# A change to a kernel

A Trainium2 kernel in raw Bass. Each change is traced through the code before it is run; then its result is given, and at the end why.

## The inputs

From the reference program:

~~~python
kernel_name = 'mk_sandwich_d1_jaxref_r8_c51f67'
~~~

The reference program's inputs, by name, type and shape:

~~~text
L0_attn_hidden_states: float32 [1, 1024, 256]
L0_attn_q_a_w: float32 [192, 256]
L0_attn_q_a_ln_w: float32 [192]
L0_attn_q_b_w: float32 [3072, 192]
L0_attn_kv_a_w: float32 [1088, 256]
L0_attn_kv_a_ln_w: float32 [64]
L0_attn_kv_b_w: float32 [4096, 64]
L0_attn_o_w: float32 [256, 2048]
L0_attn_sp_q_w: float32 [256, 256]
L0_attn_sp_k_w: float32 [256, 256]
L0_attn_sp_v_w: float32 [256, 256]
L0_attn_sp_o_w: float32 [256, 256]
L0_attn_gate_w: float32 [2, 256]
L0_attn_gate_b: float32 [2]
L0_ffn_up_kernel: float32 [256, 1024]
L0_ffn_up_bias: float32 [1024]
L0_ffn_down_kernel: float32 [1024, 256]
L0_ffn_down_bias: float32 [256]
~~~

## The kernel

This version passes the check below. Parts that the changes do not touch are left out, as marked.

~~~python
from contextlib import ExitStack
import numpy as np
import concourse.bass as bass
from concourse import mybir
F32 = mybir.dt.float32
F32R = mybir.dt.float32r
I32 = mybir.dt.int32
ALU = mybir.AluOpType
ACT = mybir.ActivationFunctionType
AX = mybir.AxisListType.X
P = 128
S, HID = 1024, 256
H, NOPE, ROPE, DV = 16, 128, 64, 128
DQ = NOPE + ROPE
QR, LAT = 192, 64
PH, PD = 16, 16
F = 1024
NT = S // P
NK = HID // P
NP = H // 2
HALF = 512
W1 = QR + LAT + 2
# ... lines 23 to 29 stand in the diff
    jobs += [("kpT", 1, 0), ("spqk", 1, 0), ("spqk", 1, 1), ("kpT", 1, 1), ("spqk", 0, 0), ("spT", 2)]
    jobs += [("pe0T", 0), ("pe1T", 0), ("lat0", 0), ("lat1", 0), ("cT", 0), ("qm0T", 0), ("qm1T", 0)]
    jobs += [("pe0T", 1), ("pe1T", 1), ("lat0", 1), ("lat1", 1), ("cT", 1), ("qm0T", 1), ("qm1T", 1)]
    index = {j: n for n, j in enumerate(jobs)}
    split = ("spqk", "cT", "qm0T", "qm1T")
    act_jobs = [("w1T", 0), ("w1T", 1), ("xT", 0, 0), ("xT", 1, 0), ("spT", 0), ("xT", 1, 1), ("spT", 1), ("kpT", 0, 1),
                ("spT", 2), ("pe1T", 0), ("lat1", 0), ("pe1T", 1), ("lat1", 1)]
    by_act = [j in act_jobs for j in jobs]
# ... lines 38 to 58 stand in the diff
        stats = sb("stats", [P, NT, 6])
        mv = sb("mv", [P, NT, 2])
# ... lines 61 to 68 left out
        ident, cpair, gates, xT, wst = g["ident"], g["cpair"], g["gates"], g["ctx67"], g["wst"]
        spT = pattern_weights(g)
        s_x = [sem(f"x_in{i}") for i in range(2)]
        s_ident, s_const, s_w1, s_sp, s_spv, s_kpe, s_wpe, s_wqn, s_ln = (
# ... lines 73 to 77 left out
        pe_job = sem("pe_job")
# ... lines 79 to 81 left out
        xh_ready = sem("xh_ready")
        xl_ready = sem("xl_ready")
        lstat = sem("lstat")
        laggr = sem("laggr")
        ssq_ready = sem("ssq_ready")
# ... lines 87 to 92 stand in the diff
        pool_own = sem("pool_own")
        logits = sem("logits")
        gexp = sem("gexp")
        def evacuated(eng, n):
# ... lines 97 to 100 left out
        def half_of(i):
            return slice(i * HALF, (i + 1) * HALF)
        def sp_stage(job):
# ... lines 104 to 112 stand in the diff
            sp.dma_start(ident[:, :], a["consts"][:, 0:P]).then_inc(s_ident, 16)
            sp.dma_start(qa_nat[:, :, :], a["q_a_w"].rearrange("(m p) n -> p m n", p=96)).then_inc(s_w1, 16)
            sp.dma_start(lora_nat[:, :], a["kv_a_w"][0:LAT, :]).then_inc(s_w1, 16)
# ... lines 116 to 118 left out
            sp.dma_start(kpe_nat[:, :, :],
                         a["kv_a_w"][LAT:LAT + H * ROPE, :].rearrange("(n p) k -> p n k", p=P)).then_inc(s_kpe, 16)
            heads = a["q_b_w"].rearrange("(h d) r -> d h r", d=DQ)
            for h in range(2):
                rows = heads[NOPE:DQ].rearrange("d (n two) r -> d n two r", two=2)[:, :, h, :]
                at = slice(64 * h, 64 * h + 64)
# ... lines 125 to 127 left out
            sp.dma_start(lnkv[:, :], a["kv_a_ln_w"].rearrange("(a n) -> a n", a=1).broadcast_to((P, LAT))).then_inc(s_ln, 16)
            sp.dma_start(gate_b[:, :], a["gate_b"].rearrange("(a n) -> a n", a=1).broadcast_to((P, 2))).then_inc(s_ln, 16)
            sp.dma_start(wk[:, :, :], a["kv_b_w"].rearrange("(h d) l -> d h l", d=NOPE + DV)[0:NOPE]).then_inc(s_wqn, 16)
            sp.dma_start(wqn[:, :, :], heads[0:NOPE]).then_inc(s_wqn, 16)
            sp.dma_start(sp_nat[:, 2, :, :], a["sp_v_w"].rearrange("(m p) n -> p m n", p=P)).then_inc(s_spv, 16)
            sp.dma_start(g["cos"][:, :], a["rope"][0]).then_inc(s_const, 16)
            sp.dma_start(g["sin"][:, :], a["rope"][1]).then_inc(s_const, 16)
            for job in jobs:
                if job[0] == "spqk":
                    w, h = job[1:]
                    evacuated(sp, index[job])
                    for lo, t in enumerate(sp_stage(job)):
                        sp.dma_start(d["spqk"][w, lo, 0:P, half_of(h)], t.bitcast(F32)).then_inc(sp_stored, 16)
                elif job[0] == "lat1":
                    q = job[1]
                    n = slice(4 * q + (q == 0), 4 * q + 4)
# ... lines 144 to 154 stand in the diff
                ins.then_inc(pool_own, 1)
                pool.wait_ge(pool_own, own[0])
            link(pool.memset(g["mhalf"][:, :], -0.5))
            for q in range(2):
                four = slice(4 * q, 4 * q + 4)
                pool.wait_ge(aggr, 4 * q + 4)
                link(pool.tensor_scalar(rstd[:, four], mv[:, four, 1], 1e-5, None, ALU.add))
                pool.tensor_tensor(rstd[:, four], rstd[:, four], g["mhalf"][:, 0:4], ALU.pow).then_inc(rstd_ready, 1)
            for q in range(2):
                four = slice(4 * q, 4 * q + 4)
                pool.wait_ge(laggr, 4 * q + 4)
                link(pool.tensor_tensor(rms[:, 1, four], lmv[:, four, 0], lmv[:, four, 0], ALU.mult))
                link(pool.tensor_tensor(rms[:, 1, four], rms[:, 1, four], lmv[:, four, 1], ALU.add))
                pool.wait_ge(ssq_ready, 4 * q + 4)
                link(pool.tensor_scalar(rms[:, :, four], rms[:, :, four], 1e-6, None, ALU.add))
                pool.tensor_tensor(rms[:, :, four], rms[:, :, four],
                                   g["mhalf"][:, 0:8].rearrange("p (a b) -> p a b", a=2), ALU.pow).then_inc(rms_ready, 1)
                if q == 0:
                    evacuated(pool, index[("xT", 1, 1)])
# ... lines 174 to 181 stand in the diff
                    k, m = src.shape[0], src.shape[1]
                    mm = pe.transpose(bank[n % 8][0:m, at:at + k], src, ident[0:k, 0:k])
                    at += k
                mm.then_inc(pe_job, 1)
            pe.wait_ge(s_ident, 16)
            for n, job in enumerate(jobs):
                kind, out = job[0], bank[n % 8]
                if n >= 8:
                    evacuated(pe, n - 8)
# ... lines 191 to 194 left out
                elif kind == "w1T":
                    k = slice(job[1] * P, (job[1] + 1) * P)
                    pe.wait_ge(s_w1, 48)
                    transposes(n, [qa_nat[:, 0, k], qa_nat[:, 1, k], lora_nat[:, k], gate_nat[:, k]])
                elif kind == "proj1":
# ... lines 200 to 203 left out
                    mm.then_inc(pe_job, 1)
# ... lines 205 to 219 left out
                elif kind == "lat0":
# ... lines 221 to 224 left out
                    mm.then_inc(pe_job, 1)
                elif kind == "lat1":
# ... lines 227 to 232 left out
                    mm.then_inc(pe_job, 1)
                elif kind == "spqk":
# ... lines 235 to 239 left out
                    mm.then_inc(pe_job, 1)
# ... lines 241 to 247 left out
        def plain(n):
            job = jobs[n]
            kind, out = job[0], bank[n % 8]
            if kind == "xT":
                return xT[:, job[1], half_of(job[2])], out[:, :]
            if kind == "w1T":
                return w1T[:, job[1], :], out[:, 0:W1]
            if kind == "proj1":
                return m1[:, job[1], :], out[:, 0:W1]
# ... lines 257 to 260 left out
            return wall[:, 4 * q:4 * q + 4, c, :], out[:, :].rearrange("p (n j) -> p n j", j=P)
        def hi_of(job):
# ... lines 263 to 270 stand in the diff
                    act.activation(hi_of(job), bank[n % 8][:, :], ACT.Copy).then_inc(hi_ready, 1)
                elif by_act[n]:
                    act.wait_ge(pe_job, n + 1)
                    act.activation(*plain(n), ACT.Copy).then_inc(ev_act, 1)
                if job[0] == "proj1":
                    t = job[1]
                    evacuated(act, n)
                    if t:
                        act.wait_ge(ssq_ready, t)
                    act.activation(junk[:, :], m1[:, t, 0:QR], ACT.Square, scale=float(QR) ** -0.5,
                                   accum_out=rms[:, 0, t:t + 1]).then_inc(ssq_ready, 1)
                if job in (("proj1", 3), ("proj1", 7)):
                    k = job[1] // 4
                    evacuated(act, index[("xT", k, 1)])
                    act.activation(g["xh"][:, k, :], xT[:, k, :], ACT.Copy).then_inc(xh_ready, 1)
                if job == ("spqk", 0, 0):
                    act.wait_ge(logits, 1)
                    act.activation(gl[:, :, :], gl[:, :, :], ACT.Exp).then_inc(gexp, 1)
                if job == ("lat1", 0):
# ... lines 290 to 297 stand in the diff
                ins.then_inc(dve_own, 1)
                dve.wait_ge(dve_own, own[0])
# ... lines 300 to 307 left out
            for q in range(2):
                dve.wait_ge(rstd_ready, q + 1)
                for t in range(4 * q, 4 * q + 4):
                    dve.tensor_scalar(xn[:, t, :], xn[:, t, :], mv[:, t, 0:1], rstd[:, t:t + 1],
                                      ALU.subtract, ALU.mult).then_inc(xn_ready, 1)
            def normalise(q):
# ... lines 314 to 320 left out
                for t in range(4 * q, 4 * q + 4):
                    ins = dve.scalar_tensor_tensor(m1[:, t, 0:QR], m1[:, t, 0:QR], rms[:, 0, t:t + 1],
# ... lines 323 to 325 left out
                dve.tensor_copy(m1[:, four, QR:256], m1[:, four, P:QR]).then_inc(norm_ready, 1)
            for n, job in enumerate(jobs):
                kind = job[0]
                if kind in split:
# ... lines 330 to 332 left out
                    if kind == "qm1T":
                        dve.tensor_tensor(hi[64:P, :], src[64:P, :], hi[64:P, :].bitcast(F32),
                                          ALU.subtract).then_inc(ev_dve, 1)
                    else:
                        lo = (sp_stage(job)[1] if kind == "spqk" else
                              g["kyl" if kind == "cT" else "qm0l"][:, half_of(job[1])])
                        dve.tensor_tensor(lo, src[:, :], hi.bitcast(F32), ALU.subtract).then_inc(ev_dve, 1)
                elif not by_act[n]:
                    dve.wait_ge(pe_job, n + 1)
                    dve.tensor_copy(*plain(n)).then_inc(ev_dve, 1)
                if kind == "proj1" and job[1] % 4 == 3:
                    q = job[1] // 4
                    evacuated(dve, n)
                    for t in range(4 * q, 4 * q + 4):
                        dve.bn_stats(lstats[:, t, :], m1[:, t, QR:QR + LAT]).then_inc(lstat, 1)
# ... lines 348 to 350 left out
                    if q:
                        dve.wait_ge(s_ln, 48)
                        link(dve.tensor_tensor(gl[:, :, :], m1[:, :, 256:258],
                                               gate_b[:, :].unsqueeze(1).broadcast_to((P, NT, 2)), ALU.add))
                        link(dve.tensor_reduce(gmax[:, :], gl[:, :, :], AX, ALU.max))
                        dve.tensor_tensor(gl[:, :, :], gl[:, :, :], gmax[:, :].unsqueeze(2).broadcast_to((P, NT, 2)),
                                          ALU.subtract).then_inc(logits, 1)
                if job == ("spqk", 0, 0):
                    normalise(0)
                if job == ("lat0", 0):
                    normalise(1)
                    dve.wait_ge(gexp, 1)
                    link(dve.tensor_reduce(gsum[:, :], gl[:, :, :], AX, ALU.add))
                    link(dve.reciprocal(gsum[:, :], gsum[:, :]))
                    link(dve.tensor_tensor(gates[:, :, :], gl[:, :, :], gsum[:, :].unsqueeze(2).broadcast_to((P, NT, 2)),
# ... lines 366 to 380 stand in the diff
QPLAN = {1: {13: 1, 14: 1, 15: 2}, 2: {0: 1, 1: 1, 13: 1, 14: 1, 15: 2}, 3: {0: 1, 1: 2, 13: 1, 14: 1, 15: 2},
# ... lines 382 to 386 left out
    return 2 if v == NP else QPLAN.get(v, {}).get(s, 0)
# ... lines 388 to 407 stand in the diff
    steps = UNIT_STEP if v else UNIT_FIRST
    return {at: u for u, at in steps.items()}.get(p) if v < NP else None
def x_steps(v):
    if v == 0:
        return FIRST
    steps, pm = [], 0
    for s in range(16):
# ... lines 415 to 417 left out
        if v < NP:
            step += [("pm", pm + i) for i in range(min(PM_STEP[s], 1))]
        if v <= NP:
            step.append(("M", s))
        if v < NP:
            step += [("pm", pm + i) for i in range(1, PM_STEP[s])]
            pm += PM_STEP[s]
# ... lines 425 to 432 left out
        if v >= 2 and s == 1:
            step.append(("S", 1))
        if v <= NP and s == 9:
# ... lines 436 to 442 stand in the diff
    x_index = {}
# ... lines 444 to 447 left out
    x_tiles = [(t[0], t[1:]) for t in x_index]
# ... lines 449 to 460 stand in the diff
        raw, rot, rc = g["raw"], g["rot"], g["rc"]
        em = g["em"]
        ep = sb("ep", [P, 8, HALF])
        acc = sb("acc", [P, 2, HALF])
        pq = sb("pq", [P, 2, 2, HALF], F32R)
        with nc.sbuf_tensor("pk_f", [P, 2, 2, S], F32) as pk_f:
            pass
        pk = sb("pk", [P, 2, 2, S], F32R)
# ... lines 469 to 471 left out
        mr = sb("mr", [P, S], F32R)
# ... lines 473 to 476 left out
        ctxr = sb("ctxr", [P, HALF])
        sums = sb("sums", [P, HALF])
# ... lines 479 to 492 left out
        oT = ep[:, :, :].rearrange("p a b -> p (a b)").rearrange("p (h n) -> p h n", n=HID)
# ... lines 494 to 508 left out
        x_ready = sem("x_ready")
# ... lines 510 to 551 left out
        sign_in = sem("sign_in")
        ffn_stored = sem("ffn_stored")
# ... lines 554 to 560 stand in the diff
        QUANTIZE, SIGN = QSTEPS + 2, 15
        NBACK = 4 + 1 + 4 * PDIRECT + DIRECT
        LAST = ORDER[3]
        def x_bank(v, tile):
            return xb[x_index[(v, *tile)] % NX]
# ... lines 566 to 577 left out
        def order_of(v, u):
            return 4 * v + ORDER.index(u)
        def half_of(i):
# ... lines 581 to 591 stand in the diff
                            lo = int(slot == (2 if w == 0 else 1))
                            src = d["spqk"][w, lo, 64 * quad:64 * quad + 64, cols].rearrange(
                                "(t j p) n -> j p t n", j=2, p=PD)[j]
                            at = 64 * j + PD * slot
                            sp.dma_start(to[at:at + PD, b, :, :].bitcast(F32), src).then_inc(stack_in[b], 16)
# ... lines 597 to 599 left out
            def load_weights(v):
                if v > 1:
                    sp.wait_ge(w_lo, v - 1)
                sp.dma_start(wraw[:, :, :].rearrange("p c j -> p (c j)"), d["wst"][v]).then_inc(wraw_in, 16)
            def load_minus_one(b):
                sp.wait_ge(sel_set, 3)
                for j in range(2):
                    row = 64 * j + 3 * PD
                    sp.dma_start(pk[row:row + 1, b, :, :].rearrange("p t (c n) -> p (t c) n", n=P).bitcast(F32),
                                 sel[64 * j:64 * j + 1, :].bitcast(F32).unsqueeze(1).broadcast_to((1, 2 * S // P, P))
                                 ).then_inc(neg_in[b], 16)
            def store_pattern(i):
                w, m, h = SK[i]
                x_emptied(sp, 0, ("sk", i))
# ... lines 614 to 636 stand in the diff
                                 vf.rearrange("p (t n) -> p t n", n=HID)[:, :, 64 * q:64 * q + 64]).then_inc(vstored, 16)
# ... lines 638 to 643 stand in the diff
                    at = 64 * (hh % 2) + 3 * PD
                    sp.dma_start(pq[at:at + 1, v % 2, hh // 2, :].rearrange("o (p t) -> o p t", t=4).bitcast(F32),
                                 msp[:, hh, :].bitcast(F32)).then_inc(mrow_in, 16)
            def main_rows(pair, q):
                if pair == 0 and q == 0:
                    sp.wait_ge(zeroed, 1)
                sp.wait_ge(mm_ready, 2 * pair + q + 1)
                for h in range(2):
                    sp.dma_start(mr[64 * h:64 * h + 1, half_of(q)].rearrange("o (p t) -> o p t", t=4).bitcast(F32),
                                 ms[:, q, h, :].bitcast(F32)).then_inc(mr_in[q], 16)
            def turn(v, u):
                n = order_of(v, u)
                sp.wait_ge(raw_ready, n + 1)
                if n >= 2:
                    sp.wait_ge(roped, n - 1)
                for b in range(4):
                    o = b ^ 1
                    sp.dma_start(rot[32 * b:32 * b + 32, n % 2, :], raw[32 * o:32 * o + 32, n % 2, :]).then_inc(turned[n % 2], 16)
# ... lines 662 to 712 left out
            def load_weights_back():
                for j in range(4):
                    sp.dma_start((rot if j < 2 else rc)[:, j % 2, :], d["vo"][j]).then_inc(ctx_back, 16)
# ... lines 716 to 735 left out
                        sp.dma_start(context_tile(g, pair)[:, half_of(half)], d["ctx"][pair, :, half_of(half)]
                                     ).then_inc(ctx_back, 16)
# ... lines 738 to 741 left out
            for v in slots:
# ... lines 743 to 780 left out
                if 2 <= v <= NP:
                    sp.wait_ge(ctx_ready, 2 * (v - 2) + 2)
                    sp.dma_start(d["ctx"][v - 2, :, HALF:S], ctxr[:, :]).then_inc(ctx_stored, 16)
# ... lines 784 to 802 left out
                if v == NP + 1:
# ... lines 804 to 810 stand in the diff
                if v == 0:
                    for j in range(4):
                        x_emptied(sp, 0, ("vo", j))
                        sp.dma_start(d["vo"][j], vo_out[j][:, :]).then_inc(vo_stored, 16)
# ... lines 815 to 822 stand in the diff
            pool.memset(sel[:, :].bitcast(F32), 0.0).then_inc(sel_set, 1)
# ... lines 824 to 827 left out
            def rope(v, u):
                n = order_of(v, u)
                pool.wait_ge(turned[n % 2], 64 * (n // 2 + 1))
                pool.tensor_tensor(rot[:, n % 2, :], rot[:, n % 2, :], g["sin"][:, half_of(u % 2)],
# ... lines 832 to 838 left out
            def rope_lo_of(v, u):
# ... lines 840 to 843 left out
                pool.tensor_tensor(lo[:, v % 2, half], rc[:, n % 2, :], hi[:, v % 2, half].bitcast(F32),
                                   ALU.subtract).then_inc(rope_lo, 1)
            def add(it, s):
# ... lines 847 to 851 left out
                if kt == 1:
                    if q == 1:
                        x_wait(pool, it + 1, ("S", 0))
                    elif it >= 1:
                        x_wait(pool, it + 1, ("S", 1))
                    else:
                        x_wait(pool, 0, ("vo", 3))
                    before = em[:, j - 2:j, :]
                else:
                    pool.wait_ge(added, adds(it, q, kt - 1))
                    before = acc[:, :, :]
                pool.tensor_tensor(acc[:, :, :], before, em[:, j:j + 2, :], ALU.add).then_inc(added, 1)
            for v in slots:
                for s in range(NS):
# ... lines 866 to 869 left out
                    if s and 1 <= v <= NP:
# ... lines 871 to 878 stand in the diff
                    act.wait_ge(turned[n % 2], 64 * (n // 2))
# ... lines 880 to 883 left out
                if u < 2:
                    act.activation(qyh[:, v % 2, half_of(u)], tile[:, 1, :], ACT.Copy).then_inc(lat_hi, 1)
            def x_tile(v, tile):
                kind, i = tile
                if kind in ("pm", "mm"):
                    return
                x_wait(act, v, tile)
                src = x_bank(v, tile)
# ... lines 892 to 897 stand in the diff
                elif kind == "sv":
                    act.activation(vf[:, half_of(i)], src[:, 0, :], ACT.Copy).then_inc(x_act, 1)
# ... lines 900 to 913 left out
                elif kind == "oT":
                    to = oT[:, 2 * i:2 * i + 2, :] if i < 8 else g["spoT"][:, :, :]
# ... lines 916 to 933 left out
            for v in slots:
                it = v - 1
                for s in range(NS):
# ... lines 937 to 954 left out
                    if weights_at(v, s):
# ... lines 956 to 969 stand in the diff
                    dve.tensor_tensor(qyl[:, v % 2, half], tile[:, 1, :], qyh[:, v % 2, half].bitcast(F32),
                                      ALU.subtract).then_inc(x_dve, 1)
                else:
                    dve.tensor_tensor(rc[:, n % 2, :], tile[:, 0, :], g["cos"][:, half], ALU.mult).then_inc(x_dve, 1)
            def x_tile(v, tile):
# ... lines 975 to 977 left out
                if kind == "sk":
                    hi, lo = sk_out[i]
                    dve.wait_ge(sk_hi, i + 1)
                    dve.tensor_tensor(lo, x_bank(v, tile)[:, 0, :], hi.bitcast(F32), ALU.subtract).then_inc(x_dve, 1)
                if kind not in ("pm", "mm"):
# ... lines 983 to 985 left out
                if kind == "pm":
# ... lines 987 to 1034 left out
            def link(ins):
                links[0] += 1
                ins.then_inc(q_own, 1)
# ... lines 1038 to 1040 left out
            def quantize(c, step):
# ... lines 1042 to 1092 left out
                elif step == 17:
                    if c == 1:
                        x_wait(dve, NP - 1, ("P", LAST))
                    link(dve.tensor_copy([quantized, g["xh"][:, 1, :], g["xl"][:, 0, :], g["xl"][:, 1, :]][c], absolute))
            q_step = 0
            for v in slots:
                for s in range(NS):
# ... lines 1100 to 1102 left out
                    if weights_at(v, s):
                        dve.wait_ge(w_hi, v + 1)
                        dve.tensor_tensor(wst[:, (v + 1) % 2, 6:12, :].rearrange("p c j -> p (c j)"),
                                          wraw[:, :, :].rearrange("p c j -> p (c j)"),
                                          wst[:, (v + 1) % 2, 0:6, :].rearrange("p c j -> p (c j)").bitcast(F32),
                                          ALU.subtract).then_inc(w_lo, 1)
                    for _ in range(quantized_at(v, s)):
# ... lines 1110 to 1117 stand in the diff
                return mm
            def paired(out, pairs, rows):
                for n, (w, x) in enumerate(pairs):
                    for h in range(2):
                        at = slice(64 * h, 64 * h + rows)
                        mm = pe.matmul(out[:, h, :], w[at, :], x[at, :], start=(n == 0), stop=(n == len(pairs) - 1))
                return mm
            def main_scores(it, s, out):
                q, kt, b = s // NT, s % NT, it % 2
                keys, queries = slice(kt * P, (kt + 1) * P), half_of(q)
# ... lines 1128 to 1165 left out
            def x_tile(v, tile):
                kind, i = tile
                n = x_index[(v, *tile)]
# ... lines 1169 to 1174 stand in the diff
                    mm = main_scores(v - 1, i, out)
# ... lines 1176 to 1181 stand in the diff
                        qm0h, qm0l, qm1 = g["qm0h"][:, half], g["qm0l"][:, half], g["qm1"][:, half]
                        for part in range(2):
# ... lines 1184 to 1186 left out
                    else:
                        pairs = []
                        for k in range(NK):
# ... lines 1190 to 1192 left out
                elif kind == "pm":
# ... lines 1194 to 1196 left out
                    mm = paired(out, [(pq[:, b, tp, t::4], pk[:, b, tp, half_of(kt)])], 3 * PD)
# ... lines 1198 to 1239 left out
                elif kind == "S":
# ... lines 1241 to 1247 left out
            for v in slots:
                for s in range(NS):
# ... lines 1250 to 1254 left out
                        main_values(v - 1, s - 1)
                    if s == 1 and v >= 2:
# ... lines 1257 to 1262 stand in the diff
        return g["ctx67"][:, pair - 6, :]
    return g[PAIRED[pair]][:, 0, :].bitcast(F32)
def pattern_tile(g, quads, half):
    n = 2 * quads + half
    return g["wst"][:, n // 3, 4 * (n % 3):4 * (n % 3) + 4, :].rearrange("p c j -> p (c j)").bitcast(F32)
def output_projection(pe, g, out, t):
    half, tq = divmod(t, 4)
    for j in range(NP):
        vo = g["rot" if j < 4 else "rc"][:, j // 2 % 2, j % 2 * HID:(j % 2 + 1) * HID]
        pe.matmul(out[:, 0:HID], context_tile(g, j)[:, t * P:(t + 1) * P], vo, start=(j == 0), stop=(j == NP - 1))
    for j in range(2):
        mm = pe.matmul(out[:, HID:2 * HID], pattern_tile(g, j, half)[:, tq * P:(tq + 1) * P],
                       g["spoT"][:, j, :], start=(j == 0), stop=(j == 1))
    return mm
def epilogue(nc, a, d, g, out):
# ... lines 1278 to 1280 left out
    jobs = [("o", t) for t in range(4, NT - 1)] + [("xT", k, 0) for k in range(NK)] + [("o", NT - 1)]
# ... lines 1282 to 1285 left out
    index = {j: n for n, j in enumerate(jobs)}
    by_act = [j[0] == "down" for j in jobs]
    with ExitStack() as ctx:
        def sb(name, shape, dt=F32):
            return ctx.enter_context(nc.sbuf_tensor(name, shape, dt))
        def sem(name):
            return ctx.enter_context(nc.semaphore(name))
# ... lines 1293 to 1314 left out
        pe_job = sem("c_pe_job")
# ... lines 1316 to 1329 left out
        def evacuated(eng, n):
# ... lines 1331 to 1335 left out
            if count:
                eng.wait_ge(gelu_out, count)
                last = [j for j in jobs[:n + 1] if j[0] == "up" and j[1:] in hi_by_act]
                eng.wait_ge(h_hi[0], len(last))
# ... lines 1340 to 1344 left out
        block = ctx.enter_context(nc.Block())
        @block.sync
        def _(sp):
            sp.dma_start(res[:, :, :], a["x"].rearrange("b (t p) n -> p (b t) n", p=P)).then_inc(res_in, 16)
            sp.dma_start(ub[:, :], a["up_bias"]).then_inc(bias_in, 16)
            sp.dma_start(db[:, :], a["down_bias"]).then_inc(bias_in, 16)
            o = out.rearrange("b (t p) n -> p (b t) n", p=P)
            for t in range(NT):
                sp.wait_ge(y_ready, t + 1)
                sp.dma_start(o[:, t, :], x2[:, t, :]).then_inc(stored, 16)
            sp.wait_ge(stored, 16 * NT)
        @block.gpsimd
        def _(pool):
            def root(n):
                kind, i = order[n]
                tiles = (finals if kind == 2 else groups)[i]
                some = rstd[:, kind, tiles[0]:tiles[-1] + 1]
                pool.wait_ge(var_ready, n + 1)
                pool.tensor_scalar(some, mv[:, kind, tiles[0]:tiles[-1] + 1, 1], 1e-5, None, ALU.add).then_inc(pool_own, 1)
                pool.wait_ge(pool_own, n + 1)
                pool.tensor_tensor(some, some, g["mhalf"][:, 0:len(tiles)], ALU.pow).then_inc(rstd_ready, 1)
            def lo_of_gelu(q, m):
                wait_hi(pool, q, m)
                pool.tensor_tensor(hlo[m], hf[:, m % NHF, :], hhi[m].bitcast(F32), ALU.subtract).then_inc(h_lo[1], 1)
            for n in range(5):
                root(n)
            lo_of_gelu(0, 1)
            root(5)
            for m in (3, 5, 7):
                lo_of_gelu(0, m)
            for m in (1, 3, 5, 7):
                lo_of_gelu(1, m)
            for n in range(6, 9):
                root(n)
        @block.tensor
        def _(pe):
            def transposes(n, blocks):
                for j, src in enumerate(blocks):
                    mm = pe.transpose(bank[n % 8][:, j * P:(j + 1) * P], src, ident[:, :])
                mm.then_inc(pe_job, 1)
            for n, job in enumerate(jobs):
                kind, o = job[0], bank[n % 8]
                if n >= 8:
                    evacuated(pe, n - 8)
                if kind == "o":
                    output_projection(pe, g, o, job[1]).then_inc(pe_job, 1)
                elif kind == "xT":
                    k, q = job[1:]
                    pe.wait_ge(x2_ready, 1 if q == 0 else 3)
                    transposes(n, [x2[:, 4 * q + j, k * P:(k + 1) * P] for j in range(4)])
                elif kind == "up":
                    q, m = job[1:]
                    half = slice(q * HALF, (q + 1) * HALF)
                    evacuated(pe, index[("xT", 1, q)])
                    for i, (k, x) in enumerate([(k, x) for k in range(NK) for x in (x2h, x2l)]):
                        mm = pe.matmul(o[:, :], wup[:, k, m * P:(m + 1) * P], x[:, k, half], start=(i == 0), stop=(i == 3))
                    mm.then_inc(pe_job, 1)
                elif kind == "down":
                    q, m = job[1:]
                    for k in range(8):
                        if m == 0:
                            pe.wait_ge(h_lo[k % 2], 4 * q + k // 2 + 1)
                        pe.matmul(o[:, :], wdn[:, k, m * P:(m + 1) * P], hhi[k], start=(k == 0), stop=False)
                        mm = pe.matmul(o[:, :], wdn[:, k, m * P:(m + 1) * P], hlo[k], start=False, stop=(k == 7))
                    mm.then_inc(pe_job, 1)
                elif kind == "yT":
                    q, j = divmod(job[1], 2)
                    pe.wait_ge(ev_act, sum(by_act[:index[("down", q, 1)] + 1]))
                    transposes(n, [yT[:, m, (2 * j + t) * P:(2 * j + t + 1) * P] for t in range(2) for m in range(2)])
        @block.scalar
        def _(act):
            ups = 0
            act.wait_ge(bias_in, 32)
            for n, job in enumerate(jobs):
                kind, o = job[0], bank[n % 8]
                if kind in ("o", "yT"):
                    continue
                act.wait_ge(pe_job, n + 1)
                if kind == "xT":
                    k, q = job[1:]
                    act.activation(x2h[:, k, q * HALF:(q + 1) * HALF], o[:, :], ACT.Copy).then_inc(x2_hi, 1)
                elif kind == "up":
                    q, m = job[1:]
                    if ups >= NHF:
                        t = ups - NHF
                        act.wait_ge(h_lo[t % 2], t // 2 + 1)
                    act.activation(hf[:, m % NHF, :], o[:, :], ACT.Gelu_apprx_tanh, bias=ub[:, m:m + 1]).then_inc(gelu_out, 1)
                    if (q, m) in hi_by_act:
                        if q and m == 0:
                            act.wait_ge(pe_job, index[("down", 0, 1)] + 1)
                        act.activation(hhi[m], o[:, :], ACT.Gelu_apprx_tanh, bias=ub[:, m:m + 1]).then_inc(h_hi[0], 1)
                    ups += 1
                elif kind == "down":
                    q, m = job[1:]
                    if q:
                        act.wait_ge(pe_job, index[("yT", 1)] + 1)
                    act.activation(yT[:, m, :], o[:, :], ACT.Identity, bias=db[:, m:m + 1]).then_inc(ev_act, 1)
        @block.vector
        def _(dve):
            count = [0]
            def link(ins):
                count[0] += 1
                ins.then_inc(own, 1)
                dve.wait_ge(own, count[0])
# ... lines 1449 to 1456 left out
            def normalise(kind, i, dsts, srcs):
                dve.wait_ge(rstd_ready, order.index((kind, i)) + 1)
# ... lines 1459 to 1462 left out
            def mix(tiles):
                for stage in range(2):
                    for t in tiles:
                        n = index.get(("o", t))
                        o = stash[:, t, :] if n is None else bank[n % 8]
                        if stage == 0:
                            if n is not None:
                                dve.wait_ge(pe_job, n + 1)
                            ins = dve.tensor_scalar(ya[:, t % 4, :], o[:, HID:2 * HID], gates[:, t, 1:2], None, ALU.mult)
                            continue
                        ins = dve.scalar_tensor_tensor(ya[:, t % 4, :], o[:, 0:HID], gates[:, t, 0:1], ya[:, t % 4, :],
# ... lines 1474 to 1501 left out
            def final_norm(i, stage):
# ... lines 1503 to 1505 left out
                last = index[("yT", tiles[-1] // 2)]
                if stage == 0:
                    dve.wait_ge(pe_job, last + 1)
# ... lines 1509 to 1520 left out
            def lo_of_input(q):
                for k in range(NK):
# ... lines 1523 to 1525 left out
                    dve.tensor_tensor(x2l[:, k, half], bank[n % 8][:, :], x2h[:, k, half].bitcast(F32),
                                      ALU.subtract).then_inc(ev_dve, 1)
            def split_gelu(q, m):
                if (q, m) not in hi_by_act:
                    dve.wait_ge(gelu_out, 8 * q + m + 1)
                    if q and m == 1:
                        dve.wait_ge(pe_job, index[("down", 0, 1)] + 1)
                    dve.tensor_copy(hhi[m], hf[:, m % NHF, :]).then_inc(h_hi[1], 1)
                if m % 2 == 0:
                    wait_hi(dve, q, m)
                    dve.tensor_tensor(hlo[m], hf[:, m % NHF, :], hhi[m].bitcast(F32), ALU.subtract).then_inc(h_lo[0], 1)
# ... lines 1537 to 1567 left out
def build(nc, a, out):
# ... lines 1569 to 1582 left out
    with ExitStack() as ctx:
        def sb(name, shape, dt=F32):
            return ctx.enter_context(nc.sbuf_tensor(name, shape, dt))
        g = {"ident": sb("ident", [P, P]), "gates": sb("gates", [P, NT, 2]), "mhalf": sb("mhalf", [P, 2 * NT])}
        with ExitStack() as inner:
            def sbi(name, shape, dt=F32):
                return inner.enter_context(nc.sbuf_tensor(name, shape, dt))
            def two_types(shapes):
                with ExitStack() as before:
                    plain = {n + "_f": before.enter_context(nc.sbuf_tensor(n + "_f", shape, F32))
                             for n, shape in shapes.items()}
                return plain | {n: sbi(n, shape, F32R) for n, shape in shapes.items()}
            g |= two_types({"qm0h": [P, S], "qm0l": [P, S], "qm1": [P, S]})
            g |= {
                "cos": sbi("cos", [P, S]), "sin": sbi("sin", [P, S]),
                "cpair": sbi("cpair", [P, NT, 2, LAT]),
                "xh": sbi("xh", [P, NK, S], F32R), "xl": sbi("xl", [P, NK, S], F32R),
                "kyh": sbi("kyh", [P, S], F32R), "kyl": sbi("kyl", [P, S], F32R),
            }
# ... lines 1602 to 1613 stand in the diff
    consts[:, 0:P] = np.eye(P, dtype=np.float32)
# ... lines 1615 to 1619 left out
    angle = np.outer(inv_freq, np.arange(S, dtype=f32)).astype(f32)
# ... lines 1621 to 1640 left out
~~~

## The check

Each version is built for the chip and then run in the instruction-level simulator with its race detector on. The run must end, and the outputs must be finite and agree with the reference within bounds. A version can fail by a data race, a semaphore race, a deadlock, NaN or inf, wrong values, a read of memory that it has not written, or a refusal by the build. The simulator fills memory that was never written with NaN and refuses most reads of bytes that still belong to an earlier tile.

## Change 1, to the kernel above

~~~diff
--- before.py
+++ after.py
@@ -23,7 +23,7 @@
 MAIN_SCALE = float(DQ) ** -0.5
 PAT_SCALE = float(PD) ** -0.5
 NW = 12
-def prologue(nc, a, d, g):
+def prologue(nc, a, d, g, sem):
     jobs = [("w1T", k) for k in range(NK)] + [("xT", k, 0) for k in range(NK)] + [("spT", 0)]
     jobs += [("xT", k, 1) for k in range(NK)] + [("spT", 1)]
     jobs += [("proj1", t) for t in range(4)] + [("kpT", 0, 0), ("kpT", 0, 1)] + [("proj1", t) for t in range(4, NT)]
@@ -38,21 +38,19 @@
     with ExitStack() as ctx:
         def sb(name, shape, dt=F32):
             return ctx.enter_context(nc.sbuf_tensor(name, shape, dt))
-        def sem(name):
-            return ctx.enter_context(nc.semaphore(name))
         bank = [ctx.enter_context(nc.psum_tensor(f"a_bank{i}", [P, HALF], F32)) for i in range(8)]
         xn = sb("xn", [P, NT, HID])
         qa_nat = sb("qa_nat", [96, 2, HID])
         lora_nat = sb("lora_nat", [LAT, HID])
         gate_nat = sb("gate_nat", [2, HID])
+        wall = sb("wall", [P, NP, 6, P])
+        m1 = sb("m1", [P, NT, W1])
+        w1T = sb("w1T", [P, NK, W1])
+        wk = sb("wk", [P, H, LAT])
         sp_nat = sb("sp_nat", [P, 3, 2, HID])
         kpe_nat = sb("kpe_nat", [P, NP, HID])
         wqn = sb("wqn", [P, H, QR])
         wpe = sb("wpe", [P, NP, 256])
-        wk = sb("wk", [P, H, LAT])
-        w1T = sb("w1T", [P, NK, W1])
-        wall = sb("wall", [P, NP, 6, P])
-        m1 = sb("m1", [P, NT, W1])
         lnq = sb("lnq", [P, QR])
         lnkv = sb("lnkv", [P, LAT])
         gate_b = sb("gate_b", [P, 2])
@@ -87,6 +85,7 @@
         rms_ready = sem("rms_ready")
         norm_ready = sem("norm_ready")
         w0_hi = sem("w0_hi")
+        w0_lo = sem("w0_lo")
         w_stored = sem("w_stored")
         sp_stored = sem("sp_stored")
         dve_own = sem("dve_own")
@@ -104,9 +103,7 @@
             w, h = job[1:]
             hi, lo = (g["qyh"], g["qyl"]) if w else (g["qxh"], g["qxl"])
             return hi[:, 1, half_of(h)], lo[:, 1, half_of(h)]
-        block = ctx.enter_context(nc.Block())
-        @block.sync
-        def _(sp):
+        def sync_program(sp):
             x = a["x"].rearrange("b (t p) n -> p (b t) n", p=P)
             sp.dma_start(xn[:, 0:4, :], x[:, 0:4, :]).then_inc(s_x[0], 16)
             sp.dma_start(xn[:, 4:8, :], x[:, 4:8, :]).then_inc(s_x[1], 16)
@@ -144,11 +141,7 @@
                     evacuated(sp, index[job])
                     sp.dma_start(d["wst"].rearrange("n p c -> p n c")[:, n, :],
                                  wall[:, n, :, :].rearrange("p n c j -> p n (c j)")).then_inc(w_stored, 16)
-            sp.wait_ge(s_const, 32)
-            sp.wait_ge(sp_stored, 96)
-            sp.wait_ge(w_stored, 32)
-        @block.gpsimd
-        def _(pool):
+        def pool_program(pool):
             own = [0]
             def link(ins):
                 own[0] += 1
@@ -174,8 +167,7 @@
                 pool.wait_ge(xh_ready, q + 1)
                 pool.tensor_tensor(g["xl"][:, q, :], xT[:, q, :], g["xh"][:, q, :].bitcast(F32),
                                    ALU.subtract).then_inc(xl_ready, 1)
-        @block.tensor
-        def _(pe):
+        def tensor_program(pe):
             def transposes(n, blocks):
                 at = 0
                 for src in blocks:
@@ -263,8 +255,7 @@
             if job[0] == "spqk":
                 return sp_stage(job)[0]
             return g[{"cT": "kyh", "qm0T": "qm0h", "qm1T": "qm1"}[job[0]]][:, half_of(job[1])]
-        @block.scalar
-        def _(act):
+        def scalar_program(act):
             for n, job in enumerate(jobs):
                 if job[0] in split:
                     act.wait_ge(pe_job, n + 1)
@@ -290,8 +281,7 @@
                     evacuated(act, n)
                     act.activation(wst[:, 0, 0:6, :].rearrange("p c j -> p (c j)"),
                                    wall[:, 0, :, :].rearrange("p c j -> p (c j)"), ACT.Copy).then_inc(w0_hi, 1)
-        @block.vector
-        def _(dve):
+        def vector_program(dve):
             own = [0]
             def link(ins):
                 own[0] += 1
@@ -366,15 +356,19 @@
                                            ALU.mult))
                 if job == ("lat1", 0):
                     dve.wait_ge(w0_hi, 1)
-                    link(dve.tensor_tensor(wst[:, 0, 6:12, :].rearrange("p c j -> p (c j)"),
-                                           wall[:, 0, :, :].rearrange("p c j -> p (c j)"),
-                                           wst[:, 0, 0:6, :].rearrange("p c j -> p (c j)").bitcast(F32), ALU.subtract))
+                    dve.tensor_tensor(wst[:, 0, 6:12, :].rearrange("p c j -> p (c j)"),
+                                      wall[:, 0, :, :].rearrange("p c j -> p (c j)"),
+                                      wst[:, 0, 0:6, :].rearrange("p c j -> p (c j)").bitcast(F32),
+                                      ALU.subtract).then_inc(w0_lo, 1)
+        done = {"evacuated": evacuated, "index": index, "last": len(jobs) - 1, "w0_lo": w0_lo, "xh_ready": xh_ready,
+                "xl_ready": xl_ready, "w_stored": w_stored, "sp_stored": sp_stored, "s_const": s_const, "pe_job": pe_job}
+        return (sync_program, pool_program, tensor_program, scalar_program, vector_program), done
 def pattern_weights(g):
     flat = [g["kxl_f"][:, 1, 0:HALF], g["kxl_f"][:, 1, HALF:S], g["kxh_f"][:, 1, 0:HALF]]
     return [t.rearrange("p (k n) -> p k n", n=HID) for t in flat]
 ORDER = [0, 2, 3, 1]
 UNIT_STEP = {0: 0, 2: 1, 3: 3, 1: 5}
-UNIT_FIRST = {0: 0, 2: 1, 3: 4, 1: 6}
+UNIT_FIRST = {0: 0, 2: 1, 3: 3, 1: 4}
 PM_STEP = [0, 0, 1, 1, 2, 1, 2, 2, 2, 2, 1, 1, 1, 0, 0, 0]
 MM_LATE = 9
 QSTEPS = 18
@@ -388,20 +382,20 @@
 FIRST = [
     [("P", 0)],
     [("P", 2)],
-    [("sk", 0), ("pm", 0), ("sv", 0)],
-    [("pm", 1), ("sk", 1), ("pm", 2)],
-    [("P", 3), ("pm", 3), ("sv", 1)],
-    [("pm", 4), ("sk", 2), ("pm", 5)],
-    [("P", 1), ("pm", 6), ("oT", 0)],
-    [("pm", 7), ("sk", 3), ("pm", 8)],
-    [("oT", 1), ("pm", 9), ("sv", 2)],
-    [("pm", 10), ("oT", 2), ("pm", 11), ("sk", 4)],
-    [("pm", 12), ("oT", 3), ("pm", 13), ("sv", 3)],
-    [("pm", 14), ("oT", 4), ("oT", 5), ("pm", 15)],
-    [("oT", 6), ("oT", 7), ("mm", 0), ("oT", 8)],
-    [("mm", 1), ("mm", 2), ("vo", 0), ("mm", 3)],
-    [("mm", 4), ("vo", 1), ("mm", 5), ("mm", 6)],
-    [("mm", 7), ("vo", 2), ("vo", 3), ("mm", 8)],
+    [("sk", 0), ("sk", 1)],
+    [("P", 3), ("sv", 0), ("pm", 0), ("pm", 1)],
+    [("P", 1), ("sv", 1), ("pm", 2)],
+    [("oT", 0)],
+    [("mm", 0), ("oT", 1), ("pm", 3), ("pm", 4)],
+    [("mm", 1), ("sk", 2), ("mm", 2), ("sk", 3)],
+    [("pm", 5), ("sv", 2), ("pm", 6), ("oT", 2)],
+    [("mm", 3), ("pm", 7), ("sv", 3), ("pm", 8)],
+    [("oT", 3), ("mm", 4), ("oT", 4), ("pm", 9)],
+    [("oT", 5), ("pm", 10), ("oT", 6), ("pm", 11)],
+    [("oT", 7), ("pm", 12), ("oT", 8), ("pm", 13)],
+    [("mm", 5), ("vo", 0), ("mm", 6), ("mm", 7)],
+    [("mm", 8), ("sk", 4), ("vo", 1), ("pm", 14)],
+    [("pm", 15), ("vo", 2), ("vo", 3)],
 ]
 BY_ACT = ("S", "oT", "vo", "o", "sv")
 def unit_at(v, p):
@@ -436,7 +430,7 @@
             step.append(("S", 0))
         steps.append(step)
     return steps
-def attention(nc, a, d, g):
+def attention(nc, a, d, g, sem, done):
     NS = 16
     slots = range(NP + 2)
     xs = [x_steps(v) for v in slots]
@@ -449,12 +443,11 @@
     with ExitStack() as ctx:
         def sb(name, shape, dt=F32):
             return ctx.enter_context(nc.sbuf_tensor(name, shape, dt))
-        def sem(name):
-            return ctx.enter_context(nc.semaphore(name))
         NX = 3
-        xb = [ctx.enter_context(nc.psum_tensor(f"xb{i}", [P, 2, HALF], F32)) for i in range(NX)]
+        xb = [ctx.enter_context(nc.psum_tensor(f"xb{i}", [P, 2, HALF], F32)) for i in (1, 2)]
         pvm = ctx.enter_context(nc.psum_tensor("pvm", [P, HALF], F32))
         pvp = ctx.enter_context(nc.psum_tensor("pvp", [P, HALF], F32))
+        xb.insert(0, ctx.enter_context(nc.psum_tensor("xb0", [P, 2, HALF], F32)))
         kxh, kxl, kyh, kyl = g["kxh"], g["kxl"], g["kyh"], g["kyl"]
         qxh, qxl, qyh, qyl = g["qxh"], g["qxl"], g["qyh"], g["qyl"]
         wst = g["wst"]
@@ -554,7 +547,6 @@
         q_own = sem("q_own")
         ctx_back = sem("ctx_back")
         pat_back = [sem(f"pat_back{i}") for i in range(2)]
-        block = ctx.enter_context(nc.Block())
         DIRECT = 2 * NP - 2
         PDIRECT = NP - 2
         NSTACK = 12
@@ -581,11 +573,11 @@
             return slice(i * HALF, (i + 1) * HALF)
         def weights_at(v, s):
             return v + 1 < NP and s == (9 if v else 13)
-        @block.sync
-        def _(sp):
-            def load_stacks(v):
+        def sync_program(sp):
+            def load_stacks(v, parts=(0, 1)):
                 quad, b = v // 2, v % 2
-                for w, cols in ((0, half_of(v % 2)), (1, slice(0, S))):
+                for w in parts:
+                    cols = slice(0, S) if w else half_of(v % 2)
                     to = pk if w else pq
                     for j in range(2):
                         for slot in range(3):
@@ -614,23 +606,24 @@
                 for lo, t in enumerate(sk_out[i]):
                     sp.dma_start(d["spqk"][w, lo, m * P:(m + 1) * P, half_of(h)], t.bitcast(F32)).then_inc(sk_stored[i], 16)
             def first_slot():
-                load_stacks(0)
+                sp.wait_ge(done["sp_stored"], 96)
+                load_stacks(0, (0,))
                 turn(0, ORDER[0])
+                load_stacks(0, (1,))
                 turn(0, ORDER[1])
+                sp.wait_ge(done["w_stored"], 32)
+                sp.wait_ge(done["w0_lo"], 1)
                 sp.dma_start(o_nat, a["o_w"].rearrange("(m p) n -> p m n", p=P)).then_inc(ow_in, 16)
                 sp.dma_start(wv, a["kv_b_w"].rearrange("(h d) l -> d h l", d=NOPE + DV)[NOPE:NOPE + DV]
                              ).then_inc(ow_in, 16)
+                turn(0, ORDER[2])
                 for m in range(2):
                     sp.dma_start(spo_nat[m], a["sp_o_w"][m * P:(m + 1) * P, :]).then_inc(spo_in, 16)
                 load_minus_one(0)
                 load_weights(1)
-                store_pattern(0)
-                store_pattern(1)
-                turn(0, ORDER[2])
-                store_pattern(2)
                 turn(0, ORDER[3])
-                store_pattern(3)
-                store_pattern(4)
+                for i in range(4):
+                    store_pattern(i)
                 x_emptied(sp, 0, ("sv", 3))
                 for q in range(4):
                     sp.dma_start(d["vp"][q].rearrange("p (t n) -> p t n", t=NT),
@@ -638,6 +631,8 @@
                 sp.wait_ge(vstored, 64)
                 load_vp(0)
                 load_minus_one(1)
+                main_rows(0, 0)
+                store_pattern(4)
             def pattern_rows(v):
                 sp.wait_ge(pm_ready, v + 1)
                 for hh in range(4):
@@ -804,7 +799,8 @@
                     move_pattern(NP - 1)
                 if v < NP:
                     pattern_rows(v)
-                    main_rows(v, 0)
+                    if v:
+                        main_rows(v, 0)
                 if 1 <= v < NP:
                     sp.wait_ge(ctx_ready, 2 * (v - 1) + 1)
                     sp.dma_start(d["ctx"][v - 1, :, 0:HALF], ctxr[:, :]).then_inc(ctx_stored, 16)
@@ -815,8 +811,10 @@
             sp.wait_ge(ctx_back, 16 * NBACK)
             for s in pat_back:
                 sp.wait_ge(s, 64)
-        @block.gpsimd
-        def _(pool):
+        def pool_program(pool):
+            pool.wait_ge(done["pe_job"], done["last"] + 1)
+            done["evacuated"](pool, done["last"])
+            pool.wait_ge(done["s_const"], 32)
             pool.memset(vp[:, :, :, :, PD:32], 1.0).then_inc(cleared, 1)
             pool.memset(ones[:, :], 1.0).then_inc(cleared, 1)
             pool.memset(mr[:, :].bitcast(F32), 0.0).then_inc(zeroed, 1)
@@ -871,8 +869,7 @@
                         add(v - 1, s - 1)
                     if unit_at(v, s - 1) is not None:
                         rope(v, unit_at(v, s - 1))
-        @block.scalar
-        def _(act):
+        def scalar_program(act):
             def produce(v, u):
                 tile, n = x_bank(v, ("P", u)), order_of(v, u)
                 if n >= 2:
@@ -892,6 +889,8 @@
                 if kind == "P":
                     produce(v, i)
                 elif kind == "sk":
+                    if i == 0:
+                        act.wait_ge(done["sp_stored"], 96)
                     if i == 4:
                         act.wait_ge(sk_stored[0], 32)
                     act.activation(sk_out[i][0], src[:, 0, :], ACT.Copy).then_inc(sk_hi, 1)
@@ -956,14 +955,15 @@
                         act.wait_ge(wraw_in, 16 * (v + 1))
                         act.activation(wst[:, (v + 1) % 2, 0:6, :].rearrange("p c j -> p (c j)"),
                                        wraw[:, :, :].rearrange("p c j -> p (c j)"), ACT.Copy).then_inc(w_hi, 1)
-        @block.vector
-        def _(dve):
+        def vector_program(dve):
             def produce(v, u):
                 tile, n = x_bank(v, ("P", u)), order_of(v, u)
                 half = half_of(u % 2)
                 if n >= 2:
                     dve.wait_ge(rope_lo, n - 1)
                 dve.wait_ge(raw_ready, n + 1)
+                if n == 0:
+                    dve.wait_ge(done["s_const"], 32)
                 if u < 2:
                     dve.tensor_tensor(rc[:, n % 2, :], tile[:, 0, :], g["cos"][:, half], ALU.mult).then_inc(cos_done, 1)
                     dve.wait_ge(lat_hi, 2 * v + u + 1)
@@ -1110,8 +1110,7 @@
                         if q_step < 4 * QSTEPS:
                             quantize(*divmod(q_step, QSTEPS))
                             q_step += 1
-        @block.tensor
-        def _(pe):
+        def tensor_program(pe):
             def passes(out, pairs):
                 for n, (w, x) in enumerate(pairs):
                     mm = pe.matmul(out, w, x, start=(n == 0), stop=(n == len(pairs) - 1))
@@ -1169,6 +1168,8 @@
                 out, b = x_bank(v, tile), v % 2
                 if n >= NX:
                     x_emptied(pe, *x_tiles[n - NX])
+                else:
+                    done["evacuated"](pe, done["last"] - 6 + 2 * n)
                 if kind == "T":
                     mm = pattern_scores(v - 1, i, out)
                 elif kind == "M":
@@ -1176,6 +1177,14 @@
                 elif kind == "P":
                     if i == ORDER[0] and v:
                         pe.wait_ge(w_lo, v)
+                    if v == 0:
+                        if i == ORDER[0]:
+                            pe.wait_ge(done["w0_lo"], 1)
+                        if i < 2:
+                            done["evacuated"](pe, done["index"][("qm1T", i)])
+                        else:
+                            pe.wait_ge(done["xh_ready"], i - 1)
+                            pe.wait_ge(done["xl_ready"], i - 1)
                     hi, lo = ([wst[:, b, 6 * part + c, :] for c in range(6)] for part in range(2))
                     half = half_of(i % 2)
                     if i < 2:
@@ -1257,6 +1266,7 @@
                         pattern_values(v - 2, NT - 1)
                     if s >= 3 and s % 2 and 1 <= v <= NP:
                         pattern_values(v - 1, (s - 3) // 2)
+    return sync_program, pool_program, tensor_program, scalar_program, vector_program
 PAIRED = ("kxh", "kxl", "qxh", "qxl", "qyh", "qyl")
 def context_tile(g, pair):
     if pair >= 6:
@@ -1602,12 +1612,37 @@
             g |= two_types({n: [P, 2, S] for n in PAIRED})
             g |= two_types({"work": [P, 2, S]})
             g |= {"ctx67": g["work_f"], "wst": sbi("wst", [P, 2, NW, P], F32R)}
-            prologue(nc, a, d, g)
+            phase = inner.enter_context(ExitStack())
+            def sem(name):
+                return phase.enter_context(nc.semaphore(name))
+            before, done = prologue(nc, a, d, g, sem)
             g |= {
                 "raw": sbi("raw", [P, 2, HALF]), "rot": sbi("rot", [P, 2, HALF]), "rc": sbi("rc", [P, 2, HALF]),
                 "em": sbi("em", [P, 8, HALF]), "spoT": sbi("spoT", [P, 2, HID]),
             }
-            attention(nc, a, d, g)
+            after = attention(nc, a, d, g, sem, done)
+            block = phase.enter_context(nc.Block())
+            @block.sync
+            def _(sp):
+                before[0](sp)
+                after[0](sp)
+            @block.gpsimd
+            def _(pool):
+                before[1](pool)
+                after[1](pool)
+            @block.tensor
+            def _(pe):
+                before[2](pe)
+                after[2](pe)
+            @block.scalar
+            def _(act):
+                before[3](act)
+                after[3](act)
+            @block.vector
+            def _(dve):
+                before[4](dve)
+                after[4](dve)
+            phase.close()
             epilogue(nc, a, d, g, out)
 def constants():
     consts = np.zeros((P, P + 256), np.float32)
~~~

### Trace

1. Hunks in order.
   - `prologue` takes `sem`; its own `sem` and `Block` go.
   - Buffers `wall`, `m1`, `w1T`, `wk` move up behind `gate_nat`.
   - New semaphore `w0_lo`; the five engine bodies become returned functions.
   - The three closing SP waits (`s_const` 32, `sp_stored` 96, `w_stored` 32) go.
   - The `wst` low-part subtract increments `w0_lo` instead of `dve_own`; a `done` dict is returned.
   - `UNIT_FIRST` and `FIRST` are reordered.
   - `attention` takes `sem, done`; PSUM order becomes xb1, xb2, pvm, pvp, xb0.
   - `load_stacks` gets `parts`; `first_slot` is reordered; `main_rows(0, 0)` moves into it.
   - New waits on `done` on SP, Pool, ACT, DVE and PE.
   - `build` runs both phases in one `Block`.

2. Python scope. `prologue` returns from inside `with ExitStack()`, so its tensors are released before the functions run. The handles stay usable, as with `pk_f`, and `g |= {...}` changes the same dict in place. The consequence is that attention's buffers take the prologue's bytes with no barrier between the phases, so every overlap needs a semaphore order.

3. Overlap map, bytes from the common base.
   - Prologue: xn 0–8192, qa_nat to 10240, lora_nat to 11264, gate_nat to 12288, wall (24576) to 36864, m1 (8256) to 45120, w1T (2064) to 47184, wk (4096) from 47200 to 51296, sp_nat to 57440, kpe_nat to 65632, wqn to 77920, wpe to 86112.
   - Attention: raw 0–4096, rot to 8192, rc to 12288, em to 28672, spoT to 30720, ep to 47104, acc to 51200, pq to 59392, pk to 75776.
   - So raw/rot lie on xn, rc on qa/lora/gate, em/spoT and the start of ep on wall, the rest of ep on m1 and w1T, acc on w1T and wk, pq on wk/sp_nat/kpe, and pk on kpe/wqn.

4. Job numbers: 5 + 3 + 4 + 2 + 4 = 18, then 6 gives 24, then 7 and 7. There are 38 jobs, `last` = 37. The second group is pe0T 31, pe1T 32, lat0 33, lat1 34, cT 35, qm0T 36, qm1T 37; the first ends with qm1T at 30.

5. PSUM. Allocation gives xb1 banks 0–1, xb2 banks 2–3, pvm 4, pvp 5, xb0 6–7, and `xb.insert(0, ...)` restores index order. Job n uses bank n % 8, so the last users of banks 6, 7, 0, 1, 2, 3, 4, 5 are jobs 30 to 37.
   - `evacuated(pe, done["last"] - 6 + 2 * n)`: n=0 waits for 31 (banks 6–7), n=1 for 33 (banks 0–1), n=2 for 35 (banks 2–3). All fit.
   - pvm and pvp are written from v=1. P1 in slot 4 waits for `qm1T` 1, job 37, so banks 4 and 5 are free. Collision closes; a split job's DVE subtract takes ACT's `hi` as input, so it also stands for ACT's earlier read.

6. Can the first pq DMA overwrite wk or sp_nat while PE reads them? SP reaches `first_slot` only after its job loop, whose `lat1` branch runs `evacuated(sp, index[job])` for jobs 27 and 34. PE runs its jobs in program order, and the Trainium skill states that matmuls complete in program order. Job 34 evacuated therefore puts every read of wk, sp_nat, kpe_nat and wqn behind. `sp.wait_ge(done["sp_stored"], 96)` covers the DRAM source: three spqk jobs times two DMAs times 16. The full count 96 is the sound one.

7. pk, rot and o_nat. `turn(0, ORDER[0])` waits `raw_ready` 1, which needs PE's P0, issued after all 38 jobs. pk and rot follow it. P0 also waits `w0_lo` 1, and DVE increments that after `normalise(1)` and the gates, so the small DVE buffers are finished too. Before o_nat come `w_stored` 32 (two DMAs reading wall) and `w0_lo` (the DVE read of wall). The places of o_nat and wv are left out; both DMAs sit behind these waits wherever they lie in this map.

8. ACT and DVE writes. raw in P0 follows PE's last transpose. The rc write waits `raw_ready`. oT 0 (slot 5) writes ep over wall, and later oT tiles write over m1 too; the oT sources come from the o_nat DMA issued after `w_stored`, and PE has passed its m1 reads. spoT (oT 8) is the same through spo_in. Pool's memsets wait `pe_job` 38, `evacuated` 37 and `s_const` 32.

9. Shared g tensors.
   - sp_stage uses qxh/qxl/qyh/qyl `[:, 1]`, still being read by the spqk stores. ACT waits `sp_stored` 96 before sk 0, and DVE follows `sk_hi`. P0–P1 at v=0 write index 0 only.
   - P0 reads qm0h/qm0l/qm1 half 0 behind job 30; P1 half 1 behind job 37.
   - P2 and P3 wait xh_ready and xl_ready 1 and 2. This also ends Pool's reading of xT before sv 0, which follows P3.
   - sin is covered on Pool, and cos on DVE at n == 0.
   - kyh/kyl for mm: cT is job 35, passed by P1's wait before mm 0 in slot 6.

10. `w0_lo` in place of `link`. `dve_own` counts through `own[0]`, so one link fewer leaves its sequence consistent. The consumer PE waits `w0_lo` 1, and later lots still use `w_lo`.

11. FIRST by hand: 16 entries; P 0, 2, 3, 1 at slots 0, 1, 3, 4, equal to `UNIT_FIRST`. sk 0–4, sv 0–3, pm 0–15, oT 0–8, mm 0–8, vo 0–3 each appear once and in order.

12. Does the tighter P spacing block? P3 is unit n=2 and needs `rope_lo` 1, from P0 three slots before, the spacing UNIT_STEP gives (0 and 3). P1 is n=3 and needs `rope_lo` 2, from P2 at slot 1: again three slots. SP issues `turn` 0 and 2 early, then the loads and `turn` 3, which waits raw_ready 3 and roped 1; `turn` 1 waits raw_ready 4 and roped 2. None of those needs a later SP item.

13. SP cycle check. `load_minus_one(0)` needs sel_set 3, early on Pool. Stores 0–3 wait for sk 3 in slot 7; oT and pm before that need ow_in, spo_in and stack_in, already issued. NSTACK 12 is unchanged: two parts of six. sv 3 is slot 9. `main_rows(0, 0)` waits mm_ready 1, taken as mm 7 in slot 13. ACT's weights in slot 13 need wraw_in, issued before the turn for P1. sk 4 in slot 14 waits sk_stored[0] 32, issued long before. Store 4, pattern_rows and vo stores come after. No cycle appears. PE's wait for mm is in lines left out; P3 is three slots earlier, and P1 is two. That placement cannot be fully tested.

14. Semaphores. Both phases' semaphores are now live together. The visible ones have distinct names; part of the list is left out. `mr_in`, `stack_in` and `sk_stored` keep their totals. `phase.close()` ends the Block before the semaphores are released.

15. Weighing. The riskiest new access is the first pq DMA over wk and sp_nat, closed by `evacuated(sp, index[job])` for lat1 1 together with `sp_stored` 96. PSUM reuse closes with 31, 33 and 35. The residue is the unseen wait of mm 0 and the unseen places of vo_out and wraw, where a hang or a race would appear. On the printed lines the forecast is that the version passes.

Verdict before the run: it passes the check (chance of passing: 74 in 100).

### Result

The version failed with a data race.

~~~text
RaceCondition: Single-core race (core 0)
READ(xl) without proper synchronization with prior op WRITE(xl) which is Pool instruction #20, but this READ is only synchronized with Pool instructions through #19.
Prior Instruction I-952 :  PL TensorTensor wait:S[xh_ready]>=2 out=[dt.float32r@xl_set+1024:[[2048, 128], [1, 1024]]] in=[dt.float32@work_f_set+1024:[[2048, 128], [1, 1024]], dt.float32@xh_set+1024:[[2048, 128], [1, 1024]]] op=AluOpType.subtract  update:S[xl_ready]++1
Current Instruction I-1812 :  PE Matmult out=[dt.float32@xb1_set:[[1024, 128], [1, 512]]] in=[dt.float32r@xl_set+1024:[[2048, 128], [1, 512]], dt.float32r@wst_set+640:[[3072, 128], [1, 128]]] start_tensor_calc=False stop_tensor_calc=True tile_size=(128, 128) tile_position=(0, 0)  update:S[x_ready]++1
~~~

## Trying a fix

The message names PE instruction I-1812, which reads `xl` from offset 1024, and Pool #20, the subtract that writes those 1024 columns after `xh_ready` 2. PE was ordered only through Pool #19. With `S` = 1024, offset 1024 is `xl[:, 1, :]`, the second of the `NK` contraction chunks, not a half of the sequence. P2 is tile number 1 of `FIRST`, hence bank `xb1`; its matmuls read both chunks at columns 0 to 511. The change's `i - 1` gives P2 the count 1 on both semaphores, which covers chunk 0 only. Step 9 accepted these counts as if they followed the half. P3 gets 2, but `ORDER` puts it after P2. A repair must make P2 wait for both increments of `xl_ready`, and of `xh_ready`, where the same slip stands. The waits themselves are the place; later readers on PE follow in program order.

~~~diff
--- before.py
+++ after.py
@@ -1184,6 +1184,6 @@
                             done["evacuated"](pe, done["index"][("qm1T", i)])
                         else:
-                            pe.wait_ge(done["xh_ready"], i - 1)
-                            pe.wait_ge(done["xl_ready"], i - 1)
+                            pe.wait_ge(done["xh_ready"], 2)
+                            pe.wait_ge(done["xl_ready"], 2)
                     hi, lo = ([wst[:, b, 6 * part + c, :] for c in range(6)] for part in range(2))
                     half = half_of(i % 2)
~~~

The count 2 on each semaphore is the total that ACT and Pool post, so P2 now follows both chunk writes. Both increments come from the prologue programs and need nothing of attention, so no new cycle arises. No count or buffer changes. The remaining risk is a second race or a hang that this early stop hid, in the reordered first slot or in the reused buffers whose places are left out. Chance of passing: 77 in 100.

The patched version passed the check.

The pass confirms that waiting for both increments orders P2 behind the chunk 1 write, which cures the fault; the patched version was not run on a chip. It gives up no part of the change. "A repair must make P2 wait" for both "and of `xh_ready`" is too strong: Pool waits `xh_ready, q + 1` before each subtract, so `xl_ready` 2 already implies `xh_ready` 2. No run tested either line alone.

## Why change 1 failed

The Trainium skill's architecture page gives the deciding rule: engines run independently and synchronize only through semaphores. P0's wait for `w0_lo`, which P2 follows in program order, can reach back on Pool only as far as the second increment of `rms_ready`; the DVE wait for it is in lines left out. Pool issues the second subtract after that increment. Before the change, the prologue's own `Block` ended before attention began. A chip lacks the order too and could read stale bytes; whether its timing would show it is not run.

The trace in hindsight. Step 9 went wrong: "P2 and P3 wait xh_ready and xl_ready 1 and 2." It set down the counts and closed without asking which bytes each count releases.

Three printed lines settle that question: the shape `[P, NK, S]` in `build`, the slice in Pool's subtract, and `for k in range(NK)` in the branch for units 2 and 3.

Step 15 then called the first pq DMA the riskiest access and put the residue on lines left out, while the fault lay in an added line that was printed. The job numbers of step 4 and the bank counts of step 5 hold, and the patched version keeps them.

To carry over. When a barrier between two phases is replaced by semaphore counts, work out for each new wait which slice each increment releases and compare it with every slice the consumer reads, the contraction loop included.
